# A change to a kernel

A Trainium2 kernel in raw Bass. Each change is traced through the code before it is run; then its result is given, and at the end why.

## The inputs

From the reference program:

~~~python
kernel_name = 'mk_xattn_seq_d2_seqx_r8_d2b663'
~~~

The reference program's inputs, by name, type and shape:

~~~text
x: float32 [32, 128, 128]
ctx_1024: float32 [32, 128, 128]
itok_BxS_0_255: int32 [32, 128]
mask_BxS2_if1: int32 [32, 128]
L0_xattn_Wq: float32 [128, 128]
L0_xattn_bq: float32 [128]
L0_xattn_Wk: float32 [128, 128]
L0_xattn_bk: float32 [128]
L0_xattn_Wv: float32 [128, 128]
L0_xattn_bv: float32 [128]
L0_xattn_Wo: float32 [128, 128]
L0_xattn_bo: float32 [128]
L0_xattn_ln_gamma: float32 [128]
L0_xattn_ln_beta: float32 [128]
L1_xattn_gamma_q: float32 [128]
L1_xattn_gamma_kv: float32 [128]
L1_xattn_Wq: float32 [128, 128]
L1_xattn_Wk: float32 [128, 128]
L1_xattn_Wv: float32 [128, 128]
L1_xattn_Wo: float32 [128, 128]
~~~

## The kernel

This version passes the check below. Parts that the changes do not touch are left out, as marked.

~~~python
from contextlib import ExitStack
import concourse.bass as bass
from concourse import mybir
ALU = mybir.AluOpType
ACT = mybir.ActivationFunctionType
AX = mybir.AxisListType
F32 = mybir.dt.float32
BF16 = mybir.dt.bfloat16
I32 = mybir.dt.int32
LN_EPS = 1e-5
RMS_EPS = 1.1920929e-07
DEN_EPS = 1e-6
MASKED = -1e9
GROUP = 4
UNROLL = 2 * GROUP
TERMS = 6
# ... lines 17 to 19 left out
    def __init__(self, base, it=None):
        self.base, self.it = base, it
        self.s = base % GROUP
    def b(self, lag):
        return Count(self.base + lag, UNROLL, self.it)
    def g(self, lag):
        return Count(self.base // GROUP + lag, UNROLL // GROUP, self.it)
class Count:
    def __init__(self, first, stride, it):
        self.first, self.stride, self.it = first, stride, it
    def within(self, n):
        return 0 <= self.first < n
    def value(self, times=1, plus=0):
        v = self.first * times + plus
        if self.it is None:
            return max(v, 0)
        assert v > 0
        return v + self.it * (self.stride * times)
    def half(self):
        return Count(self.first // 2, self.stride // 2, self.it)
def xattn_kernel(nc, x, xT_in, ctx, cT_in, idx, mask, w_qk, w_rest, cols_in, rows_in, out):
    B, S, D = x.shape
    H = 16
    HD = D // H
    T = H // 2
    NG = B // GROUP
    GT = GROUP * S
    E_ROWS = TERMS * HD
    MASK_ROW = 2 * E_ROWS
    M_ROW = MASK_ROW + 1
    A_ROWS = MASK_ROW + 1
    B_ROWS = M_ROW + 2
# ... lines 52 to 58 stand in the diff
    with es:
        def sb(name, shape, dt=F32):
            return es.enter_context(nc.sbuf_tensor(name, shape, dt))
        def sem(name):
            return es.enter_context(nc.semaphore(name))
        def sems(name, n):
            return [sem(f"{name}{i}") for i in range(n)]
        q_scr = [nc.dram_tensor(f"q_scr{i}", [TERMS, D, GT], BF16).ap() for i in range(2)]
        k_scr = [nc.dram_tensor(f"k_scr{i}", [TERMS, D, GT], BF16).ap() for i in range(2)]
        ident = sb("ident", [P, P])
        wqk = sb("wqk", [P, 2, P])
        wrest = sb("wrest", [P, 6, P])
        woT, wq1T, wo1T = wrest[:, 3, :], wrest[:, 4, :], wrest[:, 5, :]
        cols = sb("cols", [P, 5])
        rows_bc = sb("rows_bc", [P, 3, P])
        ones = sb("ones", [2, GT], BF16)
# ... lines 75 to 78 left out
        eps = sb("eps", [P, GROUP + 2])
        xT = [sb(f"xT{i}", [P, GT]) for i in range(2)]
        cTk = [sb(f"cTk{i}", [P, GT]) for i in range(2)]
# ... lines 82 to 87 left out
        keep = sb("keep", [P, GT])
        mrow = sb("mrow", [1, GT], BF16)
        q3 = sb("q3", [P, 3, GT], BF16)
        k3 = sb("k3", [P, 3, GT], BF16)
        rq = sb("rq", [P, GT])
        kf = sb("kf", [P, GT])
        rk = sb("rk", [P, GT])
        qst = [sb(f"qst{i}", [P, T, 2, GT], BF16) for i in range(2)]
        kst = [sb(f"kst{i}", [P, T, GT], BF16) for i in range(2)]
# ... lines 97 to 102 left out
        negmax = sb("negmax", [P, H])
        m_hi = sb("m_hi", [H, P], BF16)
        m_lo = sb("m_lo", [H, P], BF16)
        probs = [sb(f"probs{i}", [P, CH, 4 * P]) for i in range(2)]
        pvs = sb("pvs", [P, 2, P])
        rden = sb("rden", [P, T, 2])
        on = sb("on", [P, P])
        onT = sb("onT", [P, P])
        xb = [sb(f"xb{i}", [P, P]) for i in range(2)]
        y = sb("y", [P, P])
# ... lines 113 to 119 stand in the diff
        sq_c = sb("sq_c", [P, P])
        sq_x = sb("sq_x", [P, P])
        xssq = sb("xssq", [P, 1])
        floor = sb("floor", [P, 1])
        x1T = sb("x1T", [P, P])
        q1 = sb("q1", [P, P])
        prodk = sb("prodk", [P, 3 * H, HD])
        s48 = sb("s48", [P, 3 * H])
        w48 = sb("w48", [P, 3, H])
        den = sb("den", [P, H])
        denm = sb("denm", [P, H])
        rec = sb("rec", [P, H])
        wn = sb("wn", [P, 3, H])
        prodv = sb("prodv", [P, 3, P])
        o1a = sb("o1a", [P, P])
        o1 = sb("o1", [P, P])
        o1T = sb("o1T", [P, P])
        def bank(name):
            return es.enter_context(nc.psum_tensor(name, [P, 512], F32))
        ps_a = [bank("ps_a0"), bank("ps_a1")]
        ps_b = [bank("ps_b0"), bank("ps_b1")]
        ps_tok = bank("ps_tok")
        ps_prep = bank("ps_prep")
# ... lines 143 to 148 stand in the diff
        idx_in, xres_in = sems("idx_in", 2), sems("xres_in", 2)
        q_ps, q_hi, q_r, q_mid, q_lo = [sem(n) for n in ("q_ps", "q_hi", "q_r", "q_mid", "q_lo")]
        k_ps, k_f, k_hi, k_r, k_mid, k_lo = [sem(n) for n in ("k_ps", "k_f", "k_hi", "k_r", "k_mid", "k_lo")]
        keep_ok, mrow_ok = sem("keep_ok"), sem("mrow_ok")
        q_written, k_written = sem("q_written"), sem("k_written")
        q_stacked, k_stacked = sems("q_stacked", 2), sems("k_stacked", 2)
        cssq_ok, cms_ok, crs_ok = sem("cssq_ok"), sem("cms_ok"), sem("crs_ok")
        onehot_ok, onehot2_ok = sem("onehot_ok"), sem("onehot2_ok")
        vkv_ps, v_ok, kv1_ok = sem("vkv_ps"), sem("v_ok"), sem("kv1_ok")
# ... lines 158 to 165 stand in the diff
            "selk_ps", "prodk_ok", "s48_ok", "w48_ok", "den_ok", "denm_ok", "rec_ok", "wn_ok")]
        selv_ps, prodv_ok, o1_ok, o1T_ps, o1T_ok, wo1_ps, out_ok = [sem(n) for n in (
            "selv_ps", "prodv_ok", "o1_ok", "o1T_ps", "o1T_ok", "wo1_ps", "out_ok")]
        out_stored = sems("out_stored", 2)
        FIRST, LOOP, LAST = -2 * GROUP, UNROLL, B + GROUP
        LOOPS = (B - 2 * GROUP - LOOP) // UNROLL
        def run(eng, step):
            for n in range(FIRST, LOOP):
                step(Step(n))
            with eng.Fori(0, LOOPS) as it:
# ... lines 176 to 186 left out
        def bcast_of(tensor, g):
            at = g.value(GT)
            flat = tensor.rearrange("(a b) s -> a (b s)", a=1)
            part = flat[:, at:at + GT] if g.it is None else flat[:, bass.ds(at, GT)]
            return part.to_broadcast([P, GT])
        block = es.enter_context(nc.Block())
        @block.sync
        def _(sp):
            sp.dma_start(wqk[:, :, :], w_qk).then_inc(wqk_in, 16)
            def write_scratch(scr, parts, runs, repeat, done):
                for i, (t0, n) in enumerate(runs):
                    src = parts[:, i:i + 1, :].to_broadcast([P, n, GT]) if repeat else parts[:, 0:n, :]
# ... lines 199 to 204 stand in the diff
                sp.dma_start(maskb[p][:, :], bcast_of(mask, g)).then_inc(mask_in[p], 16)
            def load_context(g, p):
                sp.dma_start(cg[p][:, :, :], rows_of(ctx, g)).then_inc(c_in[p], 16)
            def step(st):
                s = st.s
                if st.it is None and st.base == FIRST:
                    for g in range(2):
                        load_group(Count(g, 0, None), g)
# ... lines 213 to 218 stand in the diff
                b, g = st.b(1), st.g(1)
                if b.within(B):
                    qs = qst[(b.first // GROUP) % 2]
                    at = (b.first % GROUP) * S
                    for i, (m, ok) in enumerate(((m_hi, m_hi_ok), (m_lo, m_lo_ok))):
                        if i == 1 and s == 0 and g.within(NG):
                            sp.wait_ge(q_written, g.value(48, 48))
                        sp.wait_ge(ok, b.value(plus=1))
                        sp.dma_start(qs[M_ROW + i:M_ROW + i + 1, :, :, at:at + S].rearrange("p t e n -> p (t e) n"),
# ... lines 228 to 241 stand in the diff
                                     head_rows(k_scr[p], e)).then_inc(k_stacked[p], 16)
                    sp.wait_ge(mrow_ok, g.value(plus=1))
                    sp.dma_start(kst[p][MASK_ROW:MASK_ROW + 1, :, :],
                                 mrow[0:1, None, :].to_broadcast([1, T, GT])).then_inc(k_stacked[p], 16)
                    if g.first >= 2 or g.it is not None:
                        sp.wait_ge(vkv_ps, g.value(GROUP, -GROUP))
                    sp.dma_start(cTv[p][:, :], columns_of(cT_in, g)).then_inc(cv_in[p], 16)
                g = st.g(2)
# ... lines 250 to 259 stand in the diff
                    sp.wait_ge(onehot2_ok, g.value(plus=-1))
                    sp.wait_ge(onehot_ok, g.value(plus=-1))
                    sp.dma_start(idxb[p][:, :], bcast_of(idx, g)).then_inc(idx_in[p], 16)
                g = st.g(1)
                if s == 2 and g.within(NG):
                    sp.wait_ge(xb_ok, g.value(GROUP, -GROUP))
                    sp.dma_start(xres[g.first % 2][:, :, :], rows_of(x, g)).then_inc(xres_in[g.first % 2], 16)
                g = st.g(-1)
                if s == 3 and g.within(NG):
                    sp.wait_ge(out_ok, g.value(GROUP, GROUP))
                    sp.dma_start(rows_of(out, g), outg[g.first % 2][:, :, :]).then_inc(out_stored[g.first % 2], 16)
# ... lines 271 to 274 left out
        def _(pool):
            setup = [0]
            def alone(ins):
                ins.then_inc(pool_setup, 1)
                setup[0] += 1
                pool.wait_ge(pool_setup, setup[0])
            pool.memset(ones[:, :], 1.0).then_inc(ones_ok, 1)
            pool.memset(qst[1][0:2 * E_ROWS, :, :, :].rearrange("p t e n -> p (t e n)").bitcast(F32), 0.0).then_inc(qst_zero, 1)
            alone(pool.memset(ident[:, :], 0.0))
            alone(pool.affine_select(out=ident[:, :], in_=ident[:, :], compare_op=ALU.not_equal, fill=1.0,
                                     base=0, pattern=[[-1, P]], channel_multiplier=1))
            alone(pool.iota(pos[:, :], pattern=[[-1, 3]], base=1, channel_multiplier=1,
                            allow_small_or_imprecise_dtypes=True))
            alone(pool.memset(eps[:, 0:GROUP], RMS_EPS))
# ... lines 289 to 294 stand in the diff
                    v = vpad[i][:, :, :].rearrange("p (t e) c -> p t e c", e=2)
                    alone(pool.memset(v[:, :, e, 16 + HD * e:16 + HD * (e + 1)], 1.0))
            pool.sem_inc(vpad_ok, 1)
            def power(dst, base, n, ok):
                return pool.tensor_tensor(dst, base, m_half[:, 0:n], ALU.pow).then_inc(ok, 1)
            def step(st):
                s = st.s
                b = st.b(-2)
                if b.within(B):
                    pool.wait_ge(t1_ok, b.value(plus=1))
                    pool.tensor_tensor(t2[:, :], t1[:, :], rows_bc[:, 1, :], ALU.mult).then_inc(t2_ok, 1)
# ... lines 306 to 318 stand in the diff
                    pool.wait_ge(idx_in[hot_g.first % 2], hot_g.half().value(16, 16))
                    pool.wait_ge(selv_ps, hot_g.value(GROUP, -GROUP))
                b = st.b(0)
                if b.within(B):
                    g = st.g(0)
                    if s == 0:
                        pool.wait_ge(xres_in[g.first % 2], g.half().value(16, 16))
                    if b.first == 0:
# ... lines 327 to 332 stand in the diff
                    if j == 1:
                        hot_j.then_inc(onehot_ok, 1)
                g = st.g(1)
                p = g.first % 2
                if s == 0 and g.within(NG):
                    pool.wait_ge(cssq_ok, g.value(GROUP, GROUP))
                    pool.tensor_tensor(cms[:, :], cssq[p][:, :], eps[:, 0:GROUP], ALU.add).then_inc(cms_ok, 1)
                    pool.wait_ge(cms_ok, g.value(plus=1))
                    pool.wait_ge(kv1_ok, g.value(GROUP, -GROUP))
                    power(crs[p][:, :], cms[:, :], GROUP, crs_ok)
                g = st.g(2)
# ... lines 344 to 370 stand in the diff
            pe.wait_ge(wqk_in, 16)
            def step(st):
                s = st.s
                cur, ahead, after = st.b(0), st.b(2), st.b(-1)
                def scores_kq(c):
# ... lines 376 to 378 left out
                    if c == 0:
                        pe.wait_ge(m_stacked, cur.value(32, 32))
# ... lines 381 to 431 left out
                def to_tokens():
                    if after.within(B):
                        pe.wait_ge(pvs_ok, after.value(plus=1))
                        for half in range(2):
                            last = nc.tensor.transpose(ps_tok[:, P * half:P * (half + 1)], pvs[:, half, :], ident[:, :])
                        last.then_inc(tok_ps, 1)
                def to_features():
                    if after.within(B):
                        pe.wait_ge(on_ok, after.value(plus=1))
                        nc.tensor.transpose(ps_tok[:, 0:P], on[:, :], ident[:, :]).then_inc(onT_ps, 1)
                def out_proj0():
                    if after.within(B):
                        pe.wait_ge(onT_ok, after.value(plus=1))
                        nc.tensor.matmul(ps_tok[:, 0:P], onT[:, :], woT, start=True, stop=True).then_inc(wo_ps, 1)
                def l1_transpose():
# ... lines 447 to 462 stand in the diff
                    if which == 0:
# ... lines 464 to 469 stand in the diff
                    for j in range(3):
                        last = nc.tensor.matmul(ps_sel[:, P * j:P * (j + 1)],
                                                onehot[(b.first // GROUP) % 2][:, j, i * S:(i + 1) * S],
                                                kv1[b.first % 4][:, P * which:P * (which + 1)], start=True, stop=True)
                    last.then_inc(done, 1)
                def l1_out_transpose():
                    b = st.b(-3)
                    if b.within(B):
                        pe.wait_ge(o1_ok, b.value(plus=1))
                        if st.b(-2).within(B):
                            pe.wait_ge(q1_ok, st.b(-2).value(plus=1))
                        else:
                            pe.wait_ge(out_ok, b.value())
                        nc.tensor.transpose(ps_l1[:, 0:P], o1[:, :], ident[:, :]).then_inc(o1T_ps, 1)
# ... lines 484 to 488 left out
                def project_ctx():
                    b = st.b(1)
                    if not b.within(B):
                        return
                    i, p = b.first % GROUP, (b.first // GROUP) % 2
                    gb = Step(st.base - 1, st.it).g(2)
                    if s == 1 and gb.within(NG):
                        pe.wait_ge(q_r, gb.value(plus=1))
                    elif s == 2 and gb.within(NG):
                        pe.wait_ge(k_f, gb.value(plus=1))
                    else:
                        pe.wait_ge(kv1_ok, b.value())
                    if i == 0:
                        gh = Count(b.first // GROUP, UNROLL // GROUP, b.it).half()
                        pe.wait_ge(cv_in[p], gh.value(16, 16))
                    nc.tensor.matmul(ps_prep[:, 0:3 * P], cTv[p][:, i * S:(i + 1) * S],
                                     wrest[:, 0:3, :], start=True, stop=True).then_inc(vkv_ps, 1)
                def group_piece():
                    g = st.g(2)
                    if s > 1 or not g.within(NG):
                        return
# ... lines 510 to 561 stand in the diff
                act.activation(kv, kv, ACT.Copy, scale=cols[:, 4:5])
                act.activation(wq1T, wq1T, ACT.Copy, scale=cols[:, 3:4]).then_inc(wt_ok, 1)
            def step(st):
                s = st.s
                cur = st.b(0)
                g2 = st.g(2)
                def exps(c):
                    if cur.within(B):
                        act.wait_ge(b_ps, cur.value(4, c + 1))
                        if c == 0:
                            act.wait_ge(pv_ps, cur.value(plus=-1))
                        act.activation(probs[cur.first % 2][:, c, :], ps_b[c % 2][:, :], ACT.Exp, scale=SCALE).then_inc(exp_ok, 1)
# ... lines 574 to 587 stand in the diff
                    p, i = gb.first % 2, b.first % GROUP
                    if i == 0:
                        act.wait_ge(c_in[p], gb.half().value(16, 16))
# ... lines 591 to 606 stand in the diff
                        act.wait_ge(vpad_ok, 1)
                    act.wait_ge(vkv_ps, b.value(plus=1))
                    act.wait_ge(pv_ps, b.value(plus=-1))
                    v = vpad[b.first % 2][:, :, :].rearrange("p (t e) c -> p t e c", e=2)
# ... lines 611 to 640 stand in the diff
                    act.wait_ge(crs_ok, gb.value(plus=1))
# ... lines 642 to 651 stand in the diff
                    act.activation(q3[:, 0, :], ps_prep[:, :], ACT.Identity, bias=cols[:, 0:1]).then_inc(q_hi, 1)
            run(act, step)
# ... lines 654 to 660 stand in the diff
                ahead = st.b(2)
# ... lines 662 to 667 stand in the diff
                        dve.wait_ge(a_ps, ahead.value(4, c + 1))
                        if c == 0:
# ... lines 670 to 676 stand in the diff
                    dve.wait_ge(tok_ps, a.value(plus=1))
                    nc.vector.reciprocal(rden[:, :, :], pair[:, :, 16:32:HD]).then_inc(rden_ok, 1)
                    dve.wait_ge(rden_ok, a.value(plus=1))
                    dve.wait_ge(onT_ps, a.value())
                    nc.vector.tensor_tensor(on[:, :].rearrange("p (t e d) -> p t e d", e=2, d=HD),
# ... lines 682 to 687 stand in the diff
                    nc.vector.tensor_scalar(keep[:, :], maskb[g2.first % 2][:, :], 0.0, None, ALU.not_equal).then_inc(keep_ok, 1)
                if s == 2 and g2.within(NG):
# ... lines 690 to 692 left out
                    nc.vector.tensor_scalar(mrow[0:1, :], maskb[g2.first % 2][0:1, :], 0.0, MASKED / SCALE, ALU.is_equal, ALU.mult).then_inc(mrow_ok, 1)
                g = st.g(1)
                if s == 3 and g.within(NG):
                    if g.first == 0:
                        dve.wait_ge(pool_setup, SETUP_OPS)
# ... lines 698 to 712 stand in the diff
                    dve.wait_ge(q1_ok, b.value(plus=1))
                    nc.vector.tensor_tensor(prodk[:, :, :].rearrange("p (j h) d -> p j (h d)", j=3),
# ... lines 715 to 724 stand in the diff
                    dve.wait_ge(wo1_ps, c.value(plus=1))
                    if c.first % GROUP == 0:
# ... lines 727 to 742 stand in the diff
                                                   in1=s48[:, :], op0=ALU.max, op1=ALU.mult).then_inc(w48_ok, 1)
                    dve.wait_ge(w48_ok, b.value(plus=1))
                    nc.vector.tensor_reduce(den[:, :], w48[:, :, :].rearrange("p j h -> p h j"), AX.X, ALU.add).then_inc(den_ok, 1)
                max_low()
                if b.within(B):
                    dve.wait_ge(den_ok, b.value(plus=1))
                    dve.wait_ge(floor_ok, b.value(plus=1))
# ... lines 750 to 778 stand in the diff
_ROWS = ('L0_xattn_bo', 'L0_xattn_ln_gamma', 'L0_xattn_ln_beta')
def kernel(**inputs):
# ... lines 781 to 786 left out
    shape, D = x.shape, x.shape[-1]
# ... lines 788 to 811 left out
~~~

## The check

Each version is built for the chip and then run in the instruction-level simulator with its race detector on. The run must end, and the outputs must be finite and agree with the reference within bounds. A version can fail by a data race, a semaphore race, a deadlock, NaN or inf, wrong values, a read of memory that it has not written, or a refusal by the build. The simulator fills memory that was never written with NaN and refuses most reads of bytes that still belong to an earlier tile. The race detector takes semaphore waits and drains, with what follows from them, as order. Queue order serves between TensorE's matmuls and transposes, except in the row-tile case below; on another engine it does not order a compute instruction's write after an earlier compute instruction's read, whatever the distance. It also counts as data races, when nothing orders them, two engines on one PSUM bank and 32-partition quadrant, reads included; two matmuls from different row tiles of one tiling mode into one bank and quadrant; and two Pool instructions in which different Q7 cores both read or both write the same 16 partitions, the cores being counted from each operand's start partition. A wait on an engine's compute instruction covers its earlier compute instructions. Most reads of SBUF or PSUM bytes last written under another tensor's name are refused, padding included.

## Change 1, to the kernel above

~~~diff
--- before.py
+++ after.py
@@ -52,7 +52,7 @@
     CH = 4
     SCALE = float(HD) ** -0.5
     FLOOR_SCALE = DEN_EPS * HD
-    SETUP_OPS = 13
+    SETUP_OPS = 14
     P = 128
     assert S == P and D == P and NG >= 8 and NG % 2 == 0
     es = ExitStack()
@@ -113,7 +113,10 @@
         bn = sb("bn", [P, 6])
         mv = sb("mv", [P, 2])
         ve = sb("ve", [P, 1])
+        nmu = sb("nmu", [P, 1])
         rstd = sb("rstd", [P, 1])
+        nmr = sb("nmr", [P, 1])
+        zero = sb("zero", [P, 1])
         t1 = sb("t1", [P, P])
         t2 = sb("t2", [P, P])
         x1 = [sb(f"x1_{i}", [P, P]) for i in range(4)]
@@ -143,6 +146,7 @@
         ps_l1 = bank("ps_l1")
         ps_sel = bank("ps_sel")
         wqk_in, wrest_in, vec_in, ones_in = sem("wqk_in"), sem("wrest_in"), sem("vec_in"), sem("ones_in")
+        rows_ok = sem("rows_ok")
         pool_setup, ones_ok, qst_zero, vpad_ok = sem("pool_setup"), sem("ones_ok"), sem("qst_zero"), sem("vpad_ok")
         wt_ok, bv_ok, c0_ps, c0_ok = sem("wt_ok"), sem("bv_ok"), sem("c0_ps"), sem("c0_ok")
         x_in, ck_in, cv_in, c_in, mask_in = [sems(n, 2) for n in ("x_in", "ck_in", "cv_in", "c_in", "mask_in")]
@@ -158,8 +162,8 @@
         a_ps, a_max, mT_ps, m_hi_ok, m_lo_ok, m_stacked = [sem(n) for n in ("a_ps", "a_max", "mT_ps", "m_hi_ok", "m_lo_ok", "m_stacked")]
         b_ps, exp_ok, pv_ps, pvs_ok = sem("b_ps"), sem("exp_ok"), sem("pv_ps"), sem("pvs_ok")
         tok_ps, rden_ok, on_ok, onT_ps, onT_ok, wo_ps = [sem(n) for n in ("tok_ps", "rden_ok", "on_ok", "onT_ps", "onT_ok", "wo_ps")]
-        xb_ok, y_ok, bn_ok, mv_ok, ve_ok, rstd_ok, t1_ok, t2_ok, x1_ok = [sem(n) for n in (
-            "xb_ok", "y_ok", "bn_ok", "mv_ok", "ve_ok", "rstd_ok", "t1_ok", "t2_ok", "x1_ok")]
+        xb_ok, y_ok, bn_ok, mv_ok, ve_ok, nmu_ok, rstd_ok, nmr_ok, t1_ok, t2_ok, x1_ok = [sem(n) for n in (
+            "xb_ok", "y_ok", "bn_ok", "mv_ok", "ve_ok", "nmu_ok", "rstd_ok", "nmr_ok", "t1_ok", "t2_ok", "x1_ok")]
         xssq_ok, floor_ok, o1a_ok = sem("xssq_ok"), sem("floor_ok"), sem("o1a_ok")
         x1T_ps, x1T_ok, q1_ps, q1_ok = sem("x1T_ps"), sem("x1T_ok"), sem("q1_ps"), sem("q1_ok")
         selk_ps, prodk_ok, s48_ok, w48_ok, den_ok, denm_ok, rec_ok, wn_ok = [sem(n) for n in (
@@ -199,6 +203,10 @@
                     sp.dma_start(scr[t0:t0 + n].rearrange("t r n -> r t n"), src).then_inc(done, 16)
             def head_rows(scr, e):
                 return scr[:, HD * T * e:HD * T * (e + 1), :].rearrange("t (d a) n -> t d (a n)", a=T)
+            def stack_q(p):
+                for e in range(2):
+                    sp.dma_start(qst[p][E_ROWS * e:E_ROWS * (e + 1), :, e, :],
+                                 head_rows(q_scr[p], e)).then_inc(q_stacked[p], 16)
             def load_group(g, p):
                 sp.dma_start(xT[p][:, :], columns_of(xT_in, g)).then_inc(x_in[p], 16)
                 sp.dma_start(cTk[p][:, :], columns_of(cT_in, g)).then_inc(ck_in[p], 16)
@@ -213,6 +221,14 @@
                     sp.dma_start(wrest[:, :, :], w_rest).then_inc(wrest_in, 16)
                     for g in range(2):
                         load_context(Count(g, 0, None), g)
+                    sp.wait_ge(ones_ok, 1)
+                    for i in range(2):
+                        sp.dma_start(qst[i][MASK_ROW:MASK_ROW + 1, :, :, :].rearrange("p t e n -> p (t e) n"),
+                                     ones[0:1, None, :].to_broadcast([1, 2 * T, GT])).then_inc(ones_in, 16)
+                        sp.dma_start(kst[i][M_ROW:M_ROW + 2, :, :],
+                                     ones[0:2, None, :].to_broadcast([2, T, GT])).then_inc(ones_in, 16)
+                    sp.dma_start(rows_bc[:, :, :].rearrange("p a n -> p (a n)"),
+                                 rows_in.rearrange("(b a) n -> b (a n)", b=1).to_broadcast([P, 3 * P])).then_inc(rows_ok, 16)
                 g = st.g(2)
                 if s == 0 and g.first >= 2 and g.within(NG):
                     load_group(g, g.first % 2)
@@ -228,14 +244,9 @@
                                      m[:, :]).then_inc(m_stacked, 16)
                 p = g.first % 2
                 if s == 0 and g.within(NG):
-                    if not b.within(B):
-                        sp.wait_ge(q_written, g.value(48, 48))
-                    if st.it is None:
-                        sp.wait_ge(qst_zero, 2)
                     sp.wait_ge(b_ps, g.value(4 * GROUP, -4 * GROUP))
-                    for e in range(2):
-                        sp.dma_start(qst[p][E_ROWS * e:E_ROWS * (e + 1), :, e, :],
-                                     head_rows(q_scr[p], e)).then_inc(q_stacked[p], 16)
+                    if st.it is not None or g.first > 0:
+                        stack_q(p)
                     sp.wait_ge(k_written, g.value(48, 48))
                     for e in range(2):
                         sp.dma_start(kst[p][E_ROWS * e:E_ROWS * (e + 1), :, :].rearrange("p t n -> p (t n)"),
@@ -250,10 +261,14 @@
                 if s == 0 and g.first >= 2 and g.within(NG):
                     load_context(g, g.first % 2)
                 p = g.first % 2
+                if st.it is None and st.base == FIRST + 2:
+                    sp.wait_ge(q_written, 48)
+                    sp.wait_ge(qst_zero, 2)
+                    stack_q(p)
                 if s == 1 and g.within(NG):
                     sp.wait_ge(q_lo, g.value(plus=1))
                     write_scratch(q_scr[p], q3, Q_RUNS, True, q_written)
-                if s == 2 and g.within(NG):
+                if s == 3 and g.within(NG):
                     sp.wait_ge(k_lo, g.value(plus=1))
                     write_scratch(k_scr[p], k3, K_RUNS, False, k_written)
                 if s == 3 and g.within(NG):
@@ -289,6 +304,7 @@
             alone(pool.memset(eps[:, GROUP:GROUP + 1], FLOOR_SCALE * RMS_EPS))
             alone(pool.memset(eps[:, GROUP + 1:GROUP + 2], LN_EPS))
             alone(pool.memset(m_half[:, :], -0.5))
+            alone(pool.memset(zero[:, :], 0.0))
             for i in range(2):
                 alone(pool.memset(vpad[i][:, :, :], 0.0))
                 for e in range(2):
@@ -306,13 +322,6 @@
                     pool.wait_ge(t2_ok, b.value(plus=1))
                     pool.wait_ge(out_ok, b.value(plus=-3))
                     pool.tensor_tensor(x1[b.first % 4][:, :], t2[:, :], rows_bc[:, 2, :], ALU.add).then_inc(x1_ok, 1)
-                b = st.b(-3)
-                if b.within(B):
-                    pool.wait_ge(prodv_ok, b.value(plus=1))
-                    pool.tensor_tensor(o1a[:, :], prodv[:, 0, :], prodv[:, 1, :], ALU.add).then_inc(o1a_ok, 1)
-                    pool.wait_ge(o1a_ok, b.value(plus=1))
-                    pool.wait_ge(o1T_ps, b.value())
-                    pool.tensor_tensor(o1[:, :], o1a[:, :], prodv[:, 2, :], ALU.add).then_inc(o1_ok, 1)
                 hot_g = st.g(1) if s == 3 else st.g(0)
                 hot = s in (3, 0) and hot_g.within(NG)
                 if s == 3 and hot:
@@ -327,6 +336,13 @@
                         pool.wait_ge(c0_ok, 1)
                     pool.wait_ge(y_ok, b.value(plus=-1))
                     pool.tensor_tensor(xb[b.first % 2][:, :], xres[g.first % 2][:, s, :], c0[:, :], ALU.add).then_inc(xb_ok, 1)
+                b = st.b(-3)
+                if b.within(B):
+                    pool.wait_ge(prodv_ok, b.value(plus=1))
+                    pool.tensor_tensor(o1a[:, :], prodv[:, 0, :], prodv[:, 1, :], ALU.add).then_inc(o1a_ok, 1)
+                    pool.wait_ge(o1a_ok, b.value(plus=1))
+                    pool.wait_ge(o1T_ps, b.value())
+                    pool.tensor_tensor(o1[:, :], o1a[:, :], prodv[:, 2, :], ALU.add).then_inc(o1_ok, 1)
                 if hot:
                     p, j = hot_g.first % 2, (0 if s == 3 else 1)
                     hot_j = pool.tensor_scalar(onehot[p][:, j, :], idxb[p][:, :], pos[:, j:j + 1], None, ALU.is_equal)
@@ -344,27 +360,31 @@
                 if s == 1 and g.within(NG):
                     pool.wait_ge(q_mid, g.value(plus=1))
                     pool.tensor_tensor(q3[:, 2, :], rq[:, :], q3[:, 1, :], ALU.subtract).then_inc(q_lo, 1)
+                if s == 3 and g.within(NG):
+                    pool.wait_ge(k_mid, g.value(plus=1))
+                    pool.tensor_tensor(k3[:, 2, :], rk[:, :], k3[:, 1, :], ALU.subtract).then_inc(k_lo, 1)
+                b = st.b(-2)
+                if b.within(B):
+                    pool.wait_ge(xssq_ok, b.value(plus=1))
+                    pool.wait_ge(denm_ok, b.value())
+                    pool.tensor_tensor(floor[:, :], xssq[:, :], eps[:, GROUP:GROUP + 1], ALU.add).then_inc(floor_ok, 1)
+                b = st.b(-1)
+                if b.within(B):
+                    pool.wait_ge(mv_ok, b.value(plus=1))
+                    pool.tensor_tensor(ve[:, :], mv[:, 1:2], eps[:, GROUP + 1:GROUP + 2], ALU.add).then_inc(ve_ok, 1)
+                    pool.wait_ge(nmr_ok, b.value())
+                    pool.tensor_tensor(nmu[:, :], zero[:, :], mv[:, 0:1], ALU.subtract).then_inc(nmu_ok, 1)
+                    pool.wait_ge(ve_ok, b.value(plus=1))
+                    pool.wait_ge(t1_ok, b.value())
+                    power(rstd[:, :], ve[:, :], 1, rstd_ok)
+                    pool.wait_ge(nmu_ok, b.value(plus=1))
+                    pool.wait_ge(rstd_ok, b.value(plus=1))
+                    pool.tensor_tensor(nmr[:, :], nmu[:, :], rstd[:, :], ALU.mult).then_inc(nmr_ok, 1)
+                g = st.g(2)
                 if s == 2 and g.within(NG):
                     pool.wait_ge(k_hi, g.value(plus=1))
                     pool.wait_ge(k_mid, g.value())
                     pool.tensor_tensor(rk[:, :], kf[:, :], k3[:, 0, :], ALU.subtract).then_inc(k_r, 1)
-                b = st.b(-2)
-                if b.within(B):
-                    pool.wait_ge(xssq_ok, b.value(plus=1))
-                    pool.wait_ge(denm_ok, b.value())
-                    pool.tensor_tensor(floor[:, :], xssq[:, :], eps[:, GROUP:GROUP + 1], ALU.add).then_inc(floor_ok, 1)
-                b = st.b(-1)
-                if b.within(B):
-                    pool.wait_ge(mv_ok, b.value(plus=1))
-                    pool.tensor_tensor(ve[:, :], mv[:, 1:2], eps[:, GROUP + 1:GROUP + 2], ALU.add).then_inc(ve_ok, 1)
-                if b.within(B):
-                    pool.wait_ge(ve_ok, b.value(plus=1))
-                    pool.wait_ge(t1_ok, b.value())
-                    power(rstd[:, :], ve[:, :], 1, rstd_ok)
-                g = st.g(2)
-                if s == 2 and g.within(NG):
-                    pool.wait_ge(k_mid, g.value(plus=1))
-                    pool.tensor_tensor(k3[:, 2, :], rk[:, :], k3[:, 1, :], ALU.subtract).then_inc(k_lo, 1)
             run(pool, step)
         @block.tensor
         def _(pe):
@@ -447,16 +467,15 @@
                     b = st.b(-2)
                     if b.within(B):
                         pe.wait_ge(x1_ok, b.value(plus=1))
-                        pe.wait_ge(prodv_ok, b.value())
-                        nc.tensor.transpose(ps_sel[:, 3 * P:4 * P], x1[b.first % 4][:, :], ident[:, :]).then_inc(x1T_ps, 1)
+                        pe.wait_ge(out_ok, b.value(plus=-1))
+                        nc.tensor.transpose(ps_l1[:, 0:P], x1[b.first % 4][:, :], ident[:, :]).then_inc(x1T_ps, 1)
                 def l1_query():
                     b = st.b(-2)
                     if b.within(B):
                         pe.wait_ge(x1T_ok, b.value(plus=1))
-                        pe.wait_ge(out_ok, b.value(plus=-1))
                         nc.tensor.matmul(ps_l1[:, 0:P], x1T[:, :], wq1T, start=True, stop=True).then_inc(q1_ps, 1)
                 def select(which, done):
-                    b = st.b(-2)
+                    b = st.b(-2 - which)
                     if not b.within(B):
                         return
                     i = b.first % GROUP
@@ -464,6 +483,7 @@
                         if i == 0:
                             pe.wait_ge(onehot_ok, st.g(0).value(plus=1))
                             pe.wait_ge(onehot2_ok, st.g(0).value(plus=1))
+                        pe.wait_ge(prodv_ok, b.value())
                         pe.wait_ge(kv1_ok, b.value(plus=1))
                     else:
                         pe.wait_ge(prodk_ok, b.value(plus=1))
@@ -510,52 +530,46 @@
                     p = g.first % 2
                     if st.b(1).within(B):
                         pe.wait_ge(kv1_ok, st.b(1).value(plus=1))
+                    early = st.it is None and st.base < 0
+                    k_bank = ps_l1 if early else ps_prep
                     if s == 0:
                         pe.wait_ge(x_in[p], g.half().value(16, 16))
-                        pe.wait_ge(k_f, g.value())
+                        pe.wait_ge(q_r, g.value())
                         nc.tensor.matmul(ps_prep[:, :], wqk[:, 0, :], xT[p][:, :], start=True, stop=True).then_inc(q_ps, 1)
                     else:
                         pe.wait_ge(ck_in[p], g.half().value(16, 16))
-                        pe.wait_ge(q_r, g.value(plus=1))
-                        nc.tensor.matmul(ps_prep[:, :], wqk[:, 1, :], cTk[p][:, :], start=True, stop=True).then_inc(k_ps, 1)
+                        pe.wait_ge(k_f, g.value())
+                        nc.tensor.matmul(k_bank[:, :], wqk[:, 1, :], cTk[p][:, :], start=True, stop=True).then_inc(k_ps, 1)
                 if st.it is None and st.base == -1:
                     pe.wait_ge(bv_ok, 1)
                     nc.tensor.matmul(ps_tok[:, 0:P], bv_rep[:, :], woT, start=True, stop=True).then_inc(c0_ps, 1)
                 scores_kq(0)
                 scores_qk(0)
+                select(1, selv_ps)
+                to_tokens()
                 scores_kq(1)
-                to_tokens()
                 scores_qk(1)
                 l1_transpose()
+                to_features()
                 scores_kq(2)
                 scores_qk(2)
-                project_ctx()
-                to_features()
+                select(0, selk_ps)
                 l1_query()
                 scores_kq(3)
                 scores_qk(3)
+                l1_out_transpose()
                 out_proj0()
-                l1_out_transpose()
-                select(0, selk_ps)
+                project_ctx()
                 l1_out_proj()
                 max_rows()
                 values()
                 group_piece()
-                select(1, selv_ps)
             run(pe, step)
         @block.scalar
         def _(act):
             with nc.allow_non_contiguous_dma("five numbers a partition, once"):
                 act.dma_start(cols[:, :], cols_in).then_inc(vec_in, 16)
-            act.dma_start(rows_bc[:, :, :].rearrange("p a n -> p (a n)"),
-                          rows_in.rearrange("(b a) n -> b (a n)", b=1).to_broadcast([P, 3 * P])).then_inc(vec_in, 16)
-            act.wait_ge(ones_ok, 1)
-            for i in range(2):
-                act.dma_start(qst[i][MASK_ROW:MASK_ROW + 1, :, :, :].rearrange("p t e n -> p (t e) n"),
-                              ones[0:1, None, :].to_broadcast([1, 2 * T, GT])).then_inc(ones_in, 16)
-                act.dma_start(kst[i][M_ROW:M_ROW + 2, :, :],
-                              ones[0:2, None, :].to_broadcast([2, T, GT])).then_inc(ones_in, 16)
-            act.wait_ge(vec_in, 32)
+            act.wait_ge(vec_in, 16)
             def scale_weights():
                 act.wait_ge(wrest_in, 16)
                 kv = wrest[:, 1:3, :].rearrange("p a n -> p (a n)")
@@ -574,14 +588,44 @@
                 if st.it is None and st.base == FIRST + 3:
                     scale_weights()
                 exps(0)
+                if s == 3 and g2.within(NG):
+                    act.wait_ge(k_r, g2.value(plus=1))
+                    act.activation(k3[:, 1, :], rk[:, :], ACT.Copy).then_inc(k_mid, 1)
+                exps(3)
+                exps(1)
+                b = st.b(-2)
+                if b.within(B):
+                    act.wait_ge(x1T_ps, b.value(plus=1))
+                    act.wait_ge(q1_ps, b.value())
+                    act.activation(x1T[:, :], ps_l1[:, 0:P], ACT.Copy).then_inc(x1T_ok, 1)
+                b = st.b(-1)
+                if b.within(B):
+                    act.wait_ge(onT_ps, b.value(plus=1))
+                    act.wait_ge(wo_ps, b.value())
+                    act.activation(onT[:, :], ps_tok[:, 0:P], ACT.Copy).then_inc(onT_ok, 1)
+                exps(2)
+                b = st.b(-2)
+                if b.within(B):
+                    act.wait_ge(x1_ok, b.value(plus=1))
+                    act.wait_ge(floor_ok, b.value())
+                    act.wait_ge(xssq_ok, b.value())
+                    act.activation(sq_x[:, :], x1[b.first % 4][:, :], ACT.Square, scale=(FLOOR_SCALE / D) ** 0.5, accum_out=xssq[:, :]).then_inc(xssq_ok, 1)
                 if s == 1 and g2.within(NG):
                     act.wait_ge(q_r, g2.value(plus=1))
                     act.activation(q3[:, 1, :], rq[:, :], ACT.Copy).then_inc(q_mid, 1)
+                b = st.b(-2)
+                if b.within(B):
+                    act.wait_ge(q1_ps, b.value(plus=1))
+                    act.wait_ge(prodk_ok, b.value())
+                    act.activation(q1[:, :], ps_l1[:, 0:P], ACT.Copy).then_inc(q1_ok, 1)
+                if s == 2 and g2.within(NG):
+                    act.wait_ge(k_r, g2.value(plus=1))
+                    act.activation(k3[:, 1, :], rk[:, :], ACT.Copy).then_inc(k_mid, 1)
+                exps(3)
                 if s == 2 and g2.within(NG):
                     act.wait_ge(k_f, g2.value(plus=1))
                     act.wait_ge(k_written, g2.value(48))
                     act.activation(k3[:, 0, :], kf[:, :], ACT.Copy).then_inc(k_hi, 1)
-                exps(1)
                 b = st.b(2 * GROUP - 1)
                 if b.within(B):
                     gb = Count(b.first // GROUP, UNROLL // GROUP, b.it)
@@ -591,16 +635,11 @@
                         act.wait_ge(cms_ok, gb.value(plus=-1))
                     act.wait_ge(cssq_ok, b.value())
                     act.activation(sq_c[:, :], cg[p][:, i, :], ACT.Square, scale=float(D) ** -0.5, accum_out=cssq[p][:, i:i + 1]).then_inc(cssq_ok, 1)
-                b = st.b(-2)
-                if b.within(B):
-                    act.wait_ge(x1T_ps, b.value(plus=1))
-                    act.wait_ge(q1_ps, b.value())
-                    act.activation(x1T[:, :], ps_sel[:, 3 * P:4 * P], ACT.Copy).then_inc(x1T_ok, 1)
-                    act.wait_ge(x1_ok, b.value(plus=1))
-                    act.wait_ge(floor_ok, b.value())
-                    act.wait_ge(xssq_ok, b.value())
-                    act.activation(sq_x[:, :], x1[b.first % 4][:, :], ACT.Square, scale=(FLOOR_SCALE / D) ** 0.5, accum_out=xssq[:, :]).then_inc(xssq_ok, 1)
-                exps(2)
+                b = st.b(-3)
+                if b.within(B):
+                    act.wait_ge(o1T_ps, b.value(plus=1))
+                    act.wait_ge(wo1_ps, b.value())
+                    act.activation(o1T[:, :], ps_l1[:, 0:P], ACT.Copy).then_inc(o1T_ok, 1)
                 b = st.b(1)
                 if b.within(B):
                     if b.it is None and b.first == 0:
@@ -611,30 +650,6 @@
                     src = ps_prep[:, 0:P].rearrange("p (t e d) -> p t e d", e=2, d=HD)
                     act.activation(v[:, :, 0, 0:HD], src[:, :, 0, :], ACT.Copy)
                     act.activation(v[:, :, 1, HD:2 * HD], src[:, :, 1, :], ACT.Copy).then_inc(v_ok, 1)
-                b = st.b(-1)
-                if b.within(B):
-                    act.wait_ge(onT_ps, b.value(plus=1))
-                    act.wait_ge(wo_ps, b.value())
-                    act.activation(onT[:, :], ps_tok[:, 0:P], ACT.Copy).then_inc(onT_ok, 1)
-                b = st.b(-2)
-                if b.within(B):
-                    act.wait_ge(q1_ps, b.value(plus=1))
-                    act.wait_ge(prodk_ok, b.value())
-                    act.activation(q1[:, :], ps_l1[:, 0:P], ACT.Copy).then_inc(q1_ok, 1)
-                if s == 2 and g2.within(NG):
-                    act.wait_ge(k_r, g2.value(plus=1))
-                    act.activation(k3[:, 1, :], rk[:, :], ACT.Copy).then_inc(k_mid, 1)
-                exps(3)
-                b = st.b(-3)
-                if b.within(B):
-                    act.wait_ge(o1T_ps, b.value(plus=1))
-                    act.wait_ge(wo1_ps, b.value())
-                    act.activation(o1T[:, :], ps_l1[:, 0:P], ACT.Copy).then_inc(o1T_ok, 1)
-                b = st.b(2)
-                if b.within(B):
-                    act.wait_ge(mT_ps, b.value(plus=1))
-                    act.wait_ge(m_stacked, b.value(32))
-                    act.activation(m_hi[:, :], ps_a[0][0:H, 0:P], ACT.Copy).then_inc(m_hi_ok, 1)
                 b = st.b(1)
                 if b.within(B):
                     gb = Count(b.first // GROUP, UNROLL // GROUP, b.it)
@@ -642,10 +657,21 @@
                     act.wait_ge(selv_ps, b.value(plus=-3))
                     act.activation(kv1[b.first % 4][:, :], ps_prep[:, P:3 * P], ACT.Copy,
                                    scale=crs[gb.first % 2][:, b.first % GROUP:b.first % GROUP + 1]).then_inc(kv1_ok, 1)
+                b = st.b(2)
+                if b.within(B):
+                    act.wait_ge(mT_ps, b.value(plus=1))
+                    act.wait_ge(m_stacked, b.value(32))
+                    act.activation(m_hi[:, :], ps_a[0][0:H, 0:P], ACT.Copy).then_inc(m_hi_ok, 1)
                 if cur.within(B):
                     act.wait_ge(pv_ps, cur.value(plus=1))
                     act.wait_ge(tok_ps, cur.value())
                     act.activation(pvs[:, :, :].rearrange("p a n -> p (a n)"), ps_tok[:, 0:2 * P], ACT.Copy).then_inc(pvs_ok, 1)
+                b = st.b(-1)
+                if b.within(B):
+                    act.wait_ge(rstd_ok, b.value(plus=1))
+                    act.wait_ge(nmr_ok, b.value(plus=1))
+                    act.wait_ge(t2_ok, b.value())
+                    act.activation(t1[:, :], y[:, :], ACT.Identity, bias=nmr[:, :], scale=rstd[:, :]).then_inc(t1_ok, 1)
                 if s == 0 and g2.within(NG):
                     act.wait_ge(q_ps, g2.value(plus=1))
                     act.wait_ge(q_written, g2.value(48))
@@ -654,7 +680,7 @@
         @block.vector
         def _(dve):
             nc.vector.memset(qst[0][0:2 * E_ROWS, :, :, :].rearrange("p t e n -> p (t e n)").bitcast(F32), 0.0).then_inc(qst_zero, 1)
-            dve.wait_ge(vec_in, 16 * 2)
+            dve.wait_ge(vec_in, 16)
             nc.vector.tensor_copy(bv_rep[:, :], cols[:, 2:3].to_broadcast([P, P])).then_inc(bv_ok, 1)
             def step(st):
                 s = st.s
@@ -662,6 +688,7 @@
                 g2 = st.g(2)
                 if st.it is None and st.base == -1:
                     dve.wait_ge(c0_ps, 1)
+                    dve.wait_ge(rows_ok, 16)
                     nc.vector.tensor_tensor(c0[:, :], ps_tok[:, 0:P], rows_bc[:, 0, :], ALU.add).then_inc(c0_ok, 1)
                 def maxima(c):
                     if ahead.within(B):
@@ -670,7 +697,21 @@
                             dve.wait_ge(mT_ps, ahead.value())
                         nc.vector.tensor_reduce(negmax[:, 4 * c:4 * c + 4], ps_a[c % 2][:, :].rearrange("p (h k) -> p h k", h=4),
                                                 AX.X, ALU.max, negate=True).then_inc(a_max, 1)
+                def max_low():
+                    if ahead.within(B):
+                        dve.wait_ge(m_hi_ok, ahead.value(plus=1))
+                        dve.wait_ge(m_stacked, ahead.value(32))
+                        nc.vector.tensor_tensor(m_lo[:, :], ps_a[0][0:H, 0:P], m_hi[:, :], ALU.subtract).then_inc(m_lo_ok, 1)
                 maxima(0)
+                c = st.b(-3)
+                if c.within(B):
+                    dve.wait_ge(wn_ok, c.value(plus=1))
+                    dve.wait_ge(selv_ps, c.value(plus=1))
+                    dve.wait_ge(o1_ok, c.value())
+                    nc.vector.tensor_tensor(prodv[:, :, :].rearrange("p j (h d) -> p (j h) d", d=HD),
+                                            ps_sel[:, 0:3 * P].rearrange("p (c d) -> p c d", d=HD),
+                                            wn[:, :, :].rearrange("p j h -> p (j h)")[:, :, None].to_broadcast([P, 3 * H, HD]),
+                                            ALU.mult).then_inc(prodv_ok, 1)
                 a = st.b(-1)
                 if a.within(B):
                     pair = ps_tok[:, 0:2 * P].rearrange("p (t c) -> p t c", c=32)
@@ -682,6 +723,18 @@
                                             pair[:, :, 0:16].rearrange("p t (e d) -> p t e d", d=HD),
                                             rden[:, :, :, None].to_broadcast([P, T, 2, HD]), ALU.mult).then_inc(on_ok, 1)
                 maxima(1)
+                if s == 1 and g2.within(NG):
+                    dve.wait_ge(q_hi, g2.value(plus=1))
+                    dve.wait_ge(q_lo, g2.value())
+                    nc.vector.scalar_tensor_tensor(out=rq[:, :], in0=ps_prep[:, :], scalar=cols[:, 0:1],
+                                                   in1=q3[:, 0, :], op0=ALU.add, op1=ALU.subtract).then_inc(q_r, 1)
+                if s == 2 and g2.within(NG):
+                    dve.wait_ge(k_ps, g2.value(plus=1))
+                    dve.wait_ge(keep_ok, g2.value(plus=1))
+                    dve.wait_ge(k_r, g2.value())
+                    k_bank = ps_l1 if st.it is None and st.base < 0 else ps_prep
+                    nc.vector.scalar_tensor_tensor(out=kf[:, :], in0=k_bank[:, :], scalar=cols[:, 1:2],
+                                                   in1=keep[:, :], op0=ALU.add, op1=ALU.mult).then_inc(k_f, 1)
                 maxima(2)
                 if s == 1 and g2.within(NG):
                     dve.wait_ge(mask_in[g2.first % 2], g2.half().value(16, 16))
@@ -698,15 +751,6 @@
                     dve.wait_ge(idx_in[g.first % 2], g.half().value(16, 16))
                     dve.wait_ge(selv_ps, g.value(GROUP, -GROUP))
                     nc.vector.tensor_scalar(onehot[g.first % 2][:, 2, :], idxb[g.first % 2][:, :], pos[:, 2:3], None, ALU.is_equal).then_inc(onehot2_ok, 1)
-                maxima(3)
-                if a.within(B):
-                    dve.wait_ge(wo_ps, a.value(plus=1))
-                    dve.wait_ge(xb_ok, a.value(plus=1))
-                    nc.vector.tensor_tensor(y[:, :], ps_tok[:, 0:P], xb[a.first % 2][:, :], ALU.add).then_inc(y_ok, 1)
-                    dve.wait_ge(y_ok, a.value(plus=1))
-                    nc.vector.bn_stats(bn[:, :], y[:, :]).then_inc(bn_ok, 1)
-                    dve.wait_ge(bn_ok, a.value(plus=1))
-                    dve.wait_ge(ve_ok, a.value())
                 b = st.b(-2)
                 if b.within(B):
                     dve.wait_ge(selk_ps, b.value(plus=1))
@@ -715,10 +759,21 @@
                                             ps_sel[:, 0:3 * P].rearrange("p (j n) -> p j n", j=3),
                                             q1[:, None, :].to_broadcast([P, 3, P]), ALU.mult).then_inc(prodk_ok, 1)
                 if a.within(B):
-                    nc.vector.bn_aggr(mv[:, :], bn[:, :]).then_inc(mv_ok, 1)
+                    dve.wait_ge(wo_ps, a.value(plus=1))
+                    dve.wait_ge(xb_ok, a.value(plus=1))
+                    dve.wait_ge(t1_ok, a.value())
+                    nc.vector.tensor_tensor(y[:, :], ps_tok[:, 0:P], xb[a.first % 2][:, :], ALU.add).then_inc(y_ok, 1)
+                maxima(3)
+                if a.within(B):
+                    dve.wait_ge(y_ok, a.value(plus=1))
+                    nc.vector.bn_stats(bn[:, :], y[:, :]).then_inc(bn_ok, 1)
+                    dve.wait_ge(bn_ok, a.value(plus=1))
+                    dve.wait_ge(nmu_ok, a.value())
                 if b.within(B):
                     dve.wait_ge(prodk_ok, b.value(plus=1))
                     nc.vector.tensor_reduce(s48[:, :], prodk[:, :, :], AX.X, ALU.add).then_inc(s48_ok, 1)
+                if a.within(B):
+                    nc.vector.bn_aggr(mv[:, :], bn[:, :]).then_inc(mv_ok, 1)
                 c = st.b(-3)
                 if c.within(B):
                     gc = Count(c.first // GROUP, UNROLL // GROUP, c.it)
@@ -727,16 +782,6 @@
                         dve.wait_ge(out_stored[gc.first % 2], gc.half().value(16))
                     nc.vector.tensor_tensor(outg[gc.first % 2][:, c.first % GROUP, :], ps_l1[:, 0:P],
                                             x1[c.first % 4][:, :], ALU.add).then_inc(out_ok, 1)
-                def max_low():
-                    if ahead.within(B):
-                        dve.wait_ge(m_hi_ok, ahead.value(plus=1))
-                        dve.wait_ge(m_stacked, ahead.value(32))
-                        nc.vector.tensor_tensor(m_lo[:, :], ps_a[0][0:H, 0:P], m_hi[:, :], ALU.subtract).then_inc(m_lo_ok, 1)
-                def standardize():
-                    if a.within(B):
-                        dve.wait_ge(rstd_ok, a.value(plus=1))
-                        dve.wait_ge(t2_ok, a.value())
-                        nc.vector.tensor_scalar(t1[:, :], y[:, :], mv[:, 0:1], rstd[:, :], ALU.subtract, ALU.mult).then_inc(t1_ok, 1)
                 if b.within(B):
                     dve.wait_ge(s48_ok, b.value(plus=1))
                     nc.vector.scalar_tensor_tensor(out=w48[:, :, :].rearrange("p j h -> p (j h)"), in0=s48[:, :], scalar=0.0,
@@ -750,29 +795,8 @@
                     nc.vector.tensor_scalar(denm[:, :], den[:, :], floor[:, :], None, ALU.max).then_inc(denm_ok, 1)
                     dve.wait_ge(denm_ok, b.value(plus=1))
                     nc.vector.reciprocal(rec[:, :], denm[:, :]).then_inc(rec_ok, 1)
-                standardize()
-                if b.within(B):
                     dve.wait_ge(rec_ok, b.value(plus=1))
                     nc.vector.tensor_tensor(wn[:, :, :], w48[:, :, :], rec[:, None, :].to_broadcast([P, 3, H]), ALU.mult).then_inc(wn_ok, 1)
-                if b.within(B):
-                    dve.wait_ge(wn_ok, b.value(plus=1))
-                    dve.wait_ge(selv_ps, b.value(plus=1))
-                    dve.wait_ge(o1_ok, b.value())
-                    nc.vector.tensor_tensor(prodv[:, :, :].rearrange("p j (h d) -> p (j h) d", d=HD),
-                                            ps_sel[:, 0:3 * P].rearrange("p (c d) -> p c d", d=HD),
-                                            wn[:, :, :].rearrange("p j h -> p (j h)")[:, :, None].to_broadcast([P, 3 * H, HD]),
-                                            ALU.mult).then_inc(prodv_ok, 1)
-                if s == 0 and g2.within(NG):
-                    dve.wait_ge(q_hi, g2.value(plus=1))
-                    dve.wait_ge(q_lo, g2.value())
-                    nc.vector.scalar_tensor_tensor(out=rq[:, :], in0=ps_prep[:, :], scalar=cols[:, 0:1],
-                                                   in1=q3[:, 0, :], op0=ALU.add, op1=ALU.subtract).then_inc(q_r, 1)
-                if s == 1 and g2.within(NG):
-                    dve.wait_ge(k_ps, g2.value(plus=1))
-                    dve.wait_ge(keep_ok, g2.value(plus=1))
-                    dve.wait_ge(k_r, g2.value())
-                    nc.vector.scalar_tensor_tensor(out=kf[:, :], in0=ps_prep[:, :], scalar=cols[:, 1:2],
-                                                   in1=keep[:, :], op0=ALU.add, op1=ALU.mult).then_inc(k_f, 1)
             run(dve, step)
 _WEIGHTS = ('L0_xattn_Wv', 'L1_xattn_Wk', 'L1_xattn_Wv', 'L0_xattn_Wo', 'L1_xattn_Wq', 'L1_xattn_Wo')
 _COLS = ('L0_xattn_bv', 'L1_xattn_gamma_q', 'L1_xattn_gamma_kv')
~~~

### Trace

1. Hunks in diff order.
- `SETUP_OPS` goes from 13 to 14. New SBUF columns are `nmu`, `nmr` and `zero`.
- New semaphores are `rows_ok`, `nmu_ok` and `nmr_ok`.
- SP: `stack_q` is factored out. The ones rows and `rows_bc` loads move from ACT to SP. The first group's stacking moves to base FIRST+2. The `k_scr` write moves from s==2 to s==3.
- Pool: a memset of `zero`. The `o1a`/`o1` block goes after `xb`. `k_lo` moves to s==3. New ops are `nmu` and `nmr`. `k_r` stays at s==2, last in the step.
- PE: the x1 transpose goes from `ps_sel` to `ps_l1`. `select(1)` acts on b(-3). The early k matmul goes to `ps_l1`. The calls are reordered.
- ACT: the body is reordered. There is a `k_mid` block at s==3 and another at s==2, and `exps(3)` appears twice. `t1` is now made here.
- DVE: `rq` moves to s==1 and `kf` to s==2. `prodv` moves to the next step. `standardize` is gone. `y` waits on `t1_ok`.

2. Setup count. Pool `alone` calls are ident 2, pos 1, eps 3, m_half 1 and zero 1, which makes 8. For `vpad`, each i has one memset of zeros and two of ones, so 3 each and 6 in all. The total is 14, which equals `SETUP_OPS = 14`.

3. Is `rows_bc` read before it arrives? DVE waits `rows_ok, 16` before `c0`. Pool reads `rows_bc` only for b(-2), after the step at b==0 where it waits `c0_ok, 1`, and that follows the DVE wait. The chain orders the load first. `vec_in` now counts one DMA, and both ACT and DVE wait for 16.

4. The ones rows: four DMAs still increment `ones_in` by 16 each, after `sp.wait_ge(ones_ok, 1)`. They write MASK_ROW and M_ROW onward, while the two `qst` memsets cover rows 0 to 2*E_ROWS-1, so the bytes are disjoint. The line that waits on `ones_in` is not printed.

5. First trips of the group pipeline. FIRST is -8, so st.g(2) at base -8 is -2+2 = 0, and g2.first is 0 for bases -8 to -5.
- Base -8 (s=0): PE waits `x_in` 16 and `q_r` 0, then does the q matmul into `ps_prep`. ACT waits `q_ps` 1 and `q_written` 0, and makes `q_hi` 1.
- Base -7 (s=1): PE waits `ck_in` 16 and `k_f` 0. `early` holds, so the k matmul goes to `ps_l1`, giving `k_ps` 1. DVE waits `q_hi` 1 and makes `rq`, giving `q_r` 1. DVE then makes `keep`. ACT waits `q_r` 1 and makes `q_mid` 1. Pool makes `q_lo` 1. SP writes `q_scr` and brings `q_written` to 48.
The q chain closes with no missing producer.

6. Base -6 (s=2), on DVE: it waits `k_ps` 1, `keep_ok` 1 and `k_r` 0. All are met, since `keep` was issued in step -7. It reads `ps_l1`, writes `kf` and gives `k_f` 1. SP waits `q_written` 48 and `qst_zero` 2, both met, and stacks group 0.

7. Base -6 on ACT, in printed order. `exps(0)`, both `exps(3)`, `exps(1)` and `exps(2)` do nothing, since cur is -6. The s==3 block is skipped. The b(-2) and b(-1) blocks are out of range, and the s==1 block is skipped. Then comes `if s == 2 and g2.within(NG): act.wait_ge(k_r, g2.value(plus=1))`. With g2.first 0 and it None, the value is 1, so ACT waits for `k_r` >= 1. Only after that block and another `exps(3)` comes `act.wait_ge(k_f, ...)` with `k3[:, 0, :]` and `.then_inc(k_hi, 1)`.

8. Who raises `k_r`? The only printed producer is Pool's `pool.tensor_tensor(rk[:, :], kf[:, :], k3[:, 0, :], ALU.subtract).then_inc(k_r, 1)`, under s==2 and g2, after `pool.wait_ge(k_hi, g.value(plus=1))`. That is `k_hi` >= 1 for g=0. The only `k_hi` increment is the ACT line behind the `k_r` wait. ACT's stream is in order, so a later instruction cannot pass a blocked wait. Hence ACT waits `k_r` 1, Pool waits `k_hi` 1, and `k_hi` 1 sits behind ACT's wait. It is a closed cycle.

9. Could an earlier `k_r` increment break it? In the prologue, g=0 is the first group and the s==2 branch at base -6 is its first execution, so `k_r` is 0. The lines left out of ACT stand between the printed blocks and do not include a Pool instruction. The Pool region around `k_r` is printed in full. The cycle has no schedule that escapes it.

10. Is there a second fault of the same kind? `exps(3)` is placed after `exps(0)` and the s==3 `k_mid` block, and waits `b_ps` at 4*cur+4 before `exps(1)` and `exps(2)` have emptied `ps_b`. It also increments `exp_ok` twice per batch, since `exps(3)` is issued again further on. The duplicate `k_mid` would also double that count per group. These lie beyond base -6 and are not reached.

11. Does anything before the cycle race? The k matmul in `ps_l1` and the q matmul in `ps_prep` are different banks. The `rq` read of `ps_prep` follows `q_hi`, and ACT's read of that bank precedes it. The `kf` read of `ps_l1` follows `k_ps`. The `qst[0]` stacking follows `qst_zero` 2. No unordered pair appears there.

12. Weighing: the cycle between ACT and Pool over `k_r` and `k_hi` is certain and comes in the third prologue step, before any output is stored. The doubled `exps(3)` and `k_mid` would follow later. The forecast is that the run stops with engines waiting for ever.

Verdict before the run: it deadlocks (chance of passing: 2 in 100).

### Result

The version deadlocked.

~~~text
DeadlockException: Deadlock detected!
simulate(): machine quiescent with 6 timeline(s) still parked — deadlock:
  Core 0: ACT waits for PL, PL waits for ACT.
  The program has branches, so an instruction said to be still to come may never run.
  Core 0: ACT is stuck at I-3485 (Activation, kernel.py:623): k_r (Sem135) is 0 and must be >= 1. PL I-463 (TensorTensor, kernel.py:387) would add 1, but comes 1 instruction after I-462, where PL is stuck; 5 more instructions would add to it.
  Core 0: PL is stuck at I-462 (EventSemaphore, just before kernel.py:387): k_hi (Sem134) is 0 and must be >= 1. ACT I-3488 (Activation, kernel.py:628) would add 1, but comes 2 instructions after I-3485, where ACT is stuck; 5 more instructions would add to it.
  Core 0: SP is stuck at I-77 (DMACopy, kernel.py:203): k_lo (Sem137) is 0 and must be >= 1. PL I-465 (TensorTensor, kernel.py:365) would add 1, but comes 2 instructions after I-462, where PL is stuck; 5 more instructions would add to it.
  Core 0: DVE is stuck at I-4832 (EventSemaphore, just before kernel.py:729): q_hi (Sem128) is 1 and must be >= 2. ACT I-3502 (Activation, kernel.py:678) would add 1, but comes 10 instructions after I-3485, where ACT is stuck; 4 more instructions would add to it.
  Core 0: PE is stuck at I-1235 (EventSemaphore, just before kernel.py:427): wt_ok (Sem109) is 0 and must be >= 1. ACT I-3493 (Activation, kernel.py:577) would add 1, but comes 5 instructions after I-3485, where ACT is stuck.
~~~

## Trying a fix

Trace steps 7 and 8 found it: ACT parks on `k_r` (Sem135) 0 against 1, PL on `k_hi` (Sem134) 0 against 1, with the `k_hi` producer behind ACT's wait. Removing the old s == 2 `k_mid` block keeps the s == 3 one. Step 10's early `exps(3)` is the same duplicated move and goes too.

~~~diff
--- before.py
+++ after.py
@@ -592,5 +592,4 @@
                     act.wait_ge(k_r, g2.value(plus=1))
                     act.activation(k3[:, 1, :], rk[:, :], ACT.Copy).then_inc(k_mid, 1)
-                exps(3)
                 exps(1)
                 b = st.b(-2)
@@ -619,7 +618,4 @@
                     act.wait_ge(prodk_ok, b.value())
                     act.activation(q1[:, :], ps_l1[:, 0:P], ACT.Copy).then_inc(q1_ok, 1)
-                if s == 2 and g2.within(NG):
-                    act.wait_ge(k_r, g2.value(plus=1))
-                    act.activation(k3[:, 1, :], rk[:, :], ACT.Copy).then_inc(k_mid, 1)
                 exps(3)
                 if s == 2 and g2.within(NG):
~~~

ACT now reaches `k_hi` at s == 2, Pool makes `k_r` at the end of that step, and `k_mid` and `k_lo` follow at s == 3. `k_mid` rises once a group and `exp_ok` four times a batch, in bank order 0, 1, 2, 3. The steady order of PE, ACT, Pool and DVE traces through without a cycle. Left-out waits, and races in the reordered bank use that the deadlock hid, remain the risk. Chance of passing: 88 in 100.

The patched version passed the check.

The pass confirms that ACT and Pool no longer block each other; it was not run on a chip. The patch cures the fault: each `k_mid` now follows its `k_r`, one step after `k_hi`. It adds no wait and keeps the rest of the change. The numbers 0, 1, 2, 3 in the try are those of the chunks, not of banks: `ps_b[c % 2]` puts the four chunks in two banks. No run tested either hunk alone, so the harm of the early `exps(3)` is not proven. The printed lines show no further place to mend.

## Why change 1 failed

The rule, from the code and the first run's message: a wait is never met when its only increment depends on something queued behind it. In the passing kernel the `k_hi` activation stood before the `s == 2` `k_mid` block, so Pool could make `k_r` before ACT waited for it.

A chip would hang too: the Trainium skill's PSUM page says ScalarE and GpSimdE queues are strict FIFO, and its page on debugging hangs lists unsatisfiable semaphore waits as a cause.

The trace in hindsight. Steps 7 and 8 decided it. Step 9's claim that no earlier increment exists is borne out by `k_r` being 0 in the message. Step 9 is wrong only in speaking of left-out ACT lines: the kernel and the diff together print the whole ACT block, so its conclusion stands.

Step 10's second fault, the early `exps(3)` and the doubled `k_mid`, is absent from the patched version. Its "twice per batch" holds only for the increments of `exps(3)`: in all, `exp_ok` would rise five times a batch in place of four. The effect of the early `exps(3)` alone was not run; the PE waits that would decide it are left out. Step 4 left the `ones_in` wait open as unprinted; the patched version passed with those loads as the change has them, though that line stays unseen.

To carry over. When blocks of one engine's step are reordered or left behind as duplicates, check for each wait, moved or left in place, that its producer does not depend on an increment that the same engine now issues behind that wait, in that step or a later one.
